# A change to a kernel

A Trainium2 kernel in Tile for eight cores. Each change is traced through the code before it is run; then its result is given, and at the end why.

## The inputs

From the reference program:

~~~python
kernel_name = 'mk_cond_resid_d2_seqx_r4_6ac99e'
_drawn_inputs = setup_float32
def setup_float32(seed: int=0):
    np.random.seed(seed)
    _w = jnp.asarray
    def _rec_inputs():
        import jax
        import jax.numpy as jnp
        _rk = jax.random.key(0)
        x = -0.000125 + 0.9999 * jax.random.normal(jax.random.fold_in(_rk, 1), (16, 256, 256), jnp.float32)
        _lenS = 256 - jax.random.randint(jax.random.fold_in(_rk, 7), (16,), 0, max(1, 256 // 4) + 1, jnp.int32)
        _lenS2 = 256 - jax.random.randint(jax.random.fold_in(_rk, 8), (16,), 0, max(1, 256 // 4) + 1, jnp.int32)
        cond_1024 = jax.random.uniform(jax.random.fold_in(_rk, 11), (16, 256), jnp.float32, 0.0, 0.999927)
        return (x, cond_1024)
    x, cond_1024 = _rec_inputs()
    def _L0_cond_setup():
        import jax, jax.numpy as jnp
        import numpy as np
        DT = 0.001
        key = jax.random.key(0)
        k1, k2 = jax.random.split(key)
        inputs = jax.random.normal(k1, (16, 512, 256), dtype=jnp.float32)
        initial_state = jax.random.uniform(k2, (16, 256), dtype=jnp.float32)
        return {'inputs': inputs, 'initial_state': initial_state}
    _L0_cond_all = _L0_cond_setup()
    _L0_cond_in = {k: v for k, v in _L0_cond_all.items() if k in ()}
    del _L0_cond_all
    def _L1_cond_setup():
        import jax, jax.numpy as jnp
        import numpy as np
        D, HS, HE, E, K = (256, 512, 256, 8, 2)
        B, T = (4, 256)
        N_SHARED = 1
        key = jax.random.key(0)
        ks = jax.random.split(key, 9)
        g = lambda k, shape, s: jax.random.normal(k, shape, jnp.float32) * s
        return {'x': g(ks[0], (B, T, D), 1.0), 't_emb': g(ks[1], (B, D), 1.0), 'router_W': g(ks[2], (2 * D, E), 0.01), 'router_bias': jnp.zeros((E,), jnp.float32), 'w1': g(ks[3], (D, HS), 0.02), 'w3': g(ks[4], (D, HS), 0.02), 'w2': g(ks[5], (HS, D), 0.02), 'W1e': g(ks[6], (E, D, HE), 0.02), 'W2e': g(ks[7], (E, HE, D), 0.02)}
    _L1_cond_all = _L1_cond_setup()
    _L1_cond_in = {k: v for k, v in _L1_cond_all.items() if k in ('router_W', 'router_bias', 'w1', 'w3', 'w2', 'W1e', 'W2e')}
    del _L1_cond_all
    return {'x': x, 'cond_1024': cond_1024, 'L1_cond_router_W': _L1_cond_in['router_W'], 'L1_cond_router_bias': _L1_cond_in['router_bias'], 'L1_cond_w1': _L1_cond_in['w1'], 'L1_cond_w3': _L1_cond_in['w3'], 'L1_cond_w2': _L1_cond_in['w2'], 'L1_cond_W1e': _L1_cond_in['W1e'], 'L1_cond_W2e': _L1_cond_in['W2e']}
def setup_float32(seed=0):
    import zlib
    import numpy as np
    out = dict(_drawn_inputs(seed))
    spreads = {'L1_cond_router_bias': (0.0, 0.646)}
    factors = {'L1_cond_router_W': 5.024, 'L1_cond_W1e': 4.891, 'L1_cond_W2e': 4.037}
    for name, (base, spread) in spreads.items():
        noise = np.random.default_rng([zlib.crc32(name.encode()), seed]).standard_normal(out[name].shape)
        drawn = base * np.exp(spread * noise) if base else spread * noise
        out[name] = jnp.asarray(drawn.astype(out[name].dtype))
    for name, factor in factors.items():
        out[name] = (out[name] * factor).astype(out[name].dtype)
    return out
def setup_inputs():
    return {k: jnp.asarray(v).astype(jnp.bfloat16) for k, v in setup_float32(0).items()}
~~~

## The kernel

This version passes the check below.

~~~python
from concourse import bass, mybir
import concourse.tile as tile
from concourse.libnrt import PhysicalAddress, get_dma_mask_from_physical
from concourse.replica_groups import logical_to_physical_core_id
BF = mybir.dt.bfloat16
F32 = mybir.dt.float32
I16 = mybir.dt.int16
I32 = mybir.dt.int32
ACTF = mybir.ActivationFunctionType
OP = mybir.AluOpType
AX = mybir.AxisListType
ET = mybir.EngineType
NB, T, D, HS, HE, E = 2, 256, 256, 512, 256, 8
THIRD = 1.0 / 3.0
NMIN = 4
DT = 0.001
FIX = float(2 ** 24)
def input_shard_spec():
    eight = ("core_a", "core_b", "hbm")
    return {"x": (eight, None, None), "cond_1024": (eight, None)}
def peer_of(arm, rank):
    lg = arm.logical - arm.logical % 8 + rank
    phys = logical_to_physical_core_id(lg, arm.node_id_4)
    pa = PhysicalAddress.from_phys(phys, node_id=arm.node_id_4)
    return pa, get_dma_mask_from_physical(arm.pa.phys, phys)
def kernel(tc, ins, outs):
    nc = tc.nc
    x, cond = ins["x"], ins["cond_1024"]
    rW, rb = ins["L1_cond_router_W"], ins["L1_cond_router_bias"]
    w1, w3, w2 = ins["L1_cond_w1"], ins["L1_cond_w3"], ins["L1_cond_w2"]
    W1e, W2e = ins["L1_cond_W1e"], ins["L1_cond_W2e"]
    out = outs[0]
    with (
        tc.sbuf_pool(name="cst", bufs=1) as cst,
        tc.sbuf_pool(name="wk", bufs=2) as wk,
        tc.psum_pool(name="ps", bufs=1) as ps,
        tc.manual_schedule(engines={ET.PE, ET.Activation, ET.DVE, ET.Pool}),
    ):
        x_sb = [cst.tile([128, 2, D], BF, name=f"x{b}") for b in range(NB)]
        crow = cst.tile([1, NB, D], BF, name="crow")
        rw_sb = cst.tile([128, 4, E], BF, name="rw_sb")
        rb_bf = cst.tile([128, E], BF, name="rb_bf")
        w1_sb = cst.tile([128, 2, HS], BF, name="w1_sb")
        w3_sb = cst.tile([128, 2, HS], BF, name="w3_sb")
        w2_sb = cst.tile([128, 4, D], BF, name="w2_sb")
        nc.sync.dma_start(out=x_sb[0][:], in_=x[0, :, :].rearrange("(j p) d -> p j d", p=128))
        nc.scalar.dma_start(out=crow[:].rearrange("o b d -> o (b d)"), in_=cond[:, :].rearrange("(o b) d -> o (b d)", o=1))
        nc.sync.dma_start(out=x_sb[1][:], in_=x[1, :, :].rearrange("(j p) d -> p j d", p=128))
        nc.sync.dma_start(out=rw_sb[:], in_=rW[:, :].rearrange("(k p) e -> p k e", p=128))
        nc.sync.dma_start(out=w1_sb[:], in_=w1[:, :].rearrange("(k p) h -> p k h", p=128))
        nc.sync.dma_start(out=w3_sb[:], in_=w3[:, :].rearrange("(k p) h -> p k h", p=128))
        nc.sync.dma_start(out=w2_sb[:], in_=w2[:, :].rearrange("(k p) h -> p k h", p=128))
        e1_all = cst.tile([128, E + 1, 2, HE], BF, name="e1_all")
        e2_all = cst.tile([128, E + 1, 2, D], BF, name="e2_all")
        for e in range(0, E, 4):
            nc.sync.dma_start(out=e1_all[:, e:e + 4, :, :], in_=W1e[e:e + 4, :, :].rearrange("e (k p) h -> p e k h", p=128))
        for e in range(0, E, 4):
            nc.sync.dma_start(out=e2_all[:, e:e + 4, :, :], in_=W2e[e:e + 4, :, :].rearrange("e (k p) h -> p e k h", p=128))
        ones = cst.tile([128, T], BF, name="ones")
        zer = cst.tile([128, 512], BF, name="zer")
        tri2 = cst.tile([128, T], BF, name="tri2")
        tri = tri2[:, 0:128]
        ident = cst.tile([128, 128], BF, name="ident")
        ident3 = cst.tile([128, 128], BF, name="ident3")
        warm = cst.tile([128, 1], F32, name="warm")
        nc.vector.memset(zer[:], 0.0)
        nc.gpsimd.memset(ones[:], 1.0)
        nc.gpsimd.affine_select(out=tri2[:], in_=ones[:], compare_op=OP.is_ge, fill=0.0, base=0,
                                pattern=[[1, T]], channel_multiplier=-1)
        nc.gpsimd.affine_select(out=ident[:], in_=tri, compare_op=OP.is_ge, fill=0.0, base=0,
                                pattern=[[-1, 128]], channel_multiplier=1)
        nc.gpsimd.tensor_scalar(out=ident3[:], in0=ident[:], scalar1=3.0, scalar2=None, op0=OP.mult)
        with nc.allow_non_contiguous_dma(reason="small"):
            nc.gpsimd.dma_start(out=rb_bf[:], in_=rb[:].partition_broadcast(128))
        selp = cst.tile([128, 4, 16], F32, name="selp")
        nc.gpsimd.memset(selp[:], -1e30)
        vt = cst.tile([128, 4, 8], F32, name="vt")
        nc.gpsimd.memset(vt[:], -1e30)
        rbf = cst.tile([128, E], F32, name="rbf")
        nc.scalar.activation(warm[:], zer[:, 0:1], ACTF.Silu)
        def warm_pe(n):
            for _ in range(n):
                nc.tensor.matmul(wps[:], lhsT=zer[:, 0:128], rhs=zer[:], start=True, stop=True)
        c_bf = cst.tile([128, 2, NB], BF, name="c_bf")
        xT = [cst.tile([128, 2, T], BF, name=f"xT{b}") for b in range(NB)]
        dFs = [cst.tile([128, 2, T], BF, name=f"dF{b}") for b in range(NB)]
        x1 = [cst.tile([128, 2, T], BF, name=f"x1_{b}") for b in range(NB)]
        wps = ps.tile([128, 512], F32, name="wps", tag="y", bufs=3)
        warm_pe(4)
        ini = cst.tile([128, 2, NB], F32, name="ini")
        I = [wk.tile([128, 2, T + 2], I32, name="I") for b in range(NB)]
        F = [wk.tile([128, 2, T + 2], I16, name="F") for b in range(NB)]
        rx = [wk.tile([128, 2, D], BF, name="rx") for b in range(NB)]
        def relu(b):
            for j in range(2):
                nc.vector.tensor_scalar(out=rx[b][:, j, :], in0=x_sb[b][:, j, :], scalar1=0.0, scalar2=None, op0=OP.max)
        def init_state():
            ci_ps = ps.tile([128, 2, NB], F32, name="ci_ps", tag="misc", bufs=1)
            for b in range(NB):
                for k in range(2):
                    nc.tensor.matmul(ci_ps[:, k, b:b + 1], lhsT=crow[:, b, k * 128:(k + 1) * 128], rhs=ones[0:1, 0:1],
                                     start=True, stop=True)
            nc.vector.tensor_scalar(out=ini[:], in0=ci_ps[:], scalar1=FIX, scalar2=None, op0=OP.mult)
            nc.gpsimd.tensor_scalar(out=c_bf[:], in0=ini[:], scalar1=1.0 / FIX, scalar2=None, op0=OP.mult)
            for b in range(NB):
                nc.vector.tensor_copy(I[b][:, :, 1:2], ini[:, :, b:b + 1])
        def cumsum(b):
            for k in range(2):
                S = ps.tile([128, 512], F32, name="S", tag="h", bufs=4)
                ks = slice(k * 128, (k + 1) * 128)
                nc.tensor.matmul(S[:, 0:T], lhsT=rx[b][:, 0, ks], rhs=tri2[:], start=True, stop=False)
                nc.tensor.matmul(S[:, 128:T], lhsT=rx[b][:, 1, ks], rhs=tri, start=False, stop=True)
                nc.scalar.activation(I[b][:, k, 2:T + 2], S[:, 0:T], ACTF.Identity, bias=ini[:, k, b:b + 1], scale=DT * FIX)
            xp = ps.tile([128, 2, 512], BF, name="xp", tag="y", bufs=3)
            for k in range(2):
                for j in range(2):
                    nc.tensor.transpose(xp[:, k, j * 128:(j + 1) * 128],
                                        x_sb[b][:, j, k * 128:(k + 1) * 128], ident[:])
            nc.scalar.copy(xT[b][:], xp[:, :, 0:T])
        def floors(b):
            hi = I[b][:].rearrange("p k t -> p (k t)").bitcast(I16).rearrange("p (k t h) -> p k t h", k=2, h=2)
            for k in range(2):
                nc.vector.tensor_scalar(out=F[b][:, k, 1:T + 2], in0=hi[:, k, 1:T + 2, 1], scalar1=-256, scalar2=None,
                                        op0=OP.bitwise_and)
        def spikes(b):
            dF = dFs[b]
            for k in range(2):
                nc.vector.tensor_tensor(out=dF[:, k, :], in0=F[b][:, k, 2:T + 2], in1=F[b][:, k, 1:T + 1], op=OP.subtract)
            for k in range(2):
                nc.vector.scalar_tensor_tensor(out=x1[b][:, k, :], in0=dF[:, k, :], scalar=1.0 / (256 * DT), in1=xT[b][:, k, :],
                                               op0=OP.mult, op1=OP.add)
        def router_c():
            nc.tensor.matmul(L[:], lhsT=zer[:, 0:128], rhs=zer[:, 0:4 * E], start=True, stop=False)
            for b in range(NB):
                for k in range(2):
                    nc.tensor.matmul(L[:, 2 * b:2 * b + 2, :], lhsT=c_bf[:, k, b:b + 1].to_broadcast([128, 128]),
                                     rhs=rw_sb[:, 2 + k, :].unsqueeze(1).to_broadcast([128, 2, E]), start=False, stop=False)
        def router_x(b):
            for j in range(2):
                for k in range(2):
                    nc.tensor.matmul(L[:, 2 * b + j, :], lhsT=xT[b][:, k, j * 128:(j + 1) * 128], rhs=rw_sb[:, k, :],
                                     start=False, stop=False)
        def router_sp(b):
            for j in range(2):
                for k in range(2):
                    for h in range(2):
                        nc.tensor.matmul(L[:, 2 * b + j, :], lhsT=dFs[b][:, k, j * 128:(j + 1) * 128], rhs=rws[:, h, k, :],
                                         start=False, stop=(b == 1 and j == 1 and k == 1 and h == 1))
        gT = [cst.tile([128, 4, T], BF, name=f"gT{b}") for b in range(NB)]
        acc = [cst.tile([128, 2, D], F32, name=f"acc{b}") for b in range(NB)]
        def up_mm(b, mp, between=None):
            a_ps = ps.tile([128, 2, T], F32, name="a_ps", tag="h", bufs=4)
            b_ps = ps.tile([128, 2, T], F32, name="b_ps", tag="h", bufs=4)
            for dst, w in ((a_ps, w1_sb), (b_ps, w3_sb)):
                if between and dst is b_ps:
                    between()
                for mm in range(2):
                    col = (mp * 2 + mm) * 128
                    for k in range(2):
                        nc.tensor.matmul(dst[:, mm, :], lhsT=w[:, k, col:col + 128], rhs=x1[b][:, k, :],
                                         start=(k == 0), stop=(k == 1))
            return b, mp, a_ps, b_ps
        def silu(u):
            b, mp, a_ps, b_ps = u
            sa = wk.tile([128, 2, T], BF, name="sa", bufs=4)
            nc.scalar.activation(sa[:], a_ps[:], ACTF.Silu)
            return b, mp, sa, b_ps
        def up(b, mp):
            return silu(up_mm(b, mp))
        def b_copy(u):
            b, mp, sa, b_ps = u
            bb = wk.tile([128, 2, T], BF, name="bb", bufs=3)
            nc.scalar.copy(bb[:], b_ps[:])
            return b, mp, sa, bb
        def glu(u):
            b, mp, sa, b_ps = u
            nc.vector.tensor_tensor(out=gT[b][:, 2 * mp:2 * mp + 2, :], in0=sa[:], in1=b_ps[:], op=OP.mult)
        def down(b, j, sh):
            js = slice(j * 128, (j + 1) * 128)
            for k4 in range(2):
                nc.tensor.matmul(sh[:, j, :], lhsT=gT[b][:, k4, js], rhs=w2_sb[:, k4, :], start=(k4 == 0), stop=False)
            for k in range(2):
                nc.tensor.matmul(sh[:, j, k * 128:(k + 1) * 128], lhsT=x1[b][:, k, js], rhs=ident3[:], start=False, stop=False)
            for k4 in range(2, 4):
                nc.tensor.matmul(sh[:, j, :], lhsT=gT[b][:, k4, js], rhs=w2_sb[:, k4, :], start=False, stop=(k4 == 3))
        def base(b, sh):
            nc.scalar.activation(acc[b][:], sh[:], ACTF.Copy, scale=THIRD)
        gt = cst.tile([128, 4, E], F32, name="gt")
        gs = cst.tile([128, 4, E], F32, name="gs")
        s = cst.tile([128, 4, E], F32, name="s")
        used = cst.tile([128, 4, E], BF, name="used")
        pidx = cst.tile([128, NB, E], I32, name="pidx")
        cs = cst.tile([128, NB, E], I32, name="cs")
        def sigmoid_pre():
            sl = cst.tile([128, 4, E], F32, name="sl")
            th = cst.tile([128, 4, E], F32, name="th")
            mn = cst.tile([128, 4, E], F32, name="mn")
            nc.vector.tensor_scalar(out=mn[:], in0=L[:], scalar1=-1.0, scalar2=None, op0=OP.min)
            rc = cst.tile([128, 4, E], F32, name="rc")
            nc.vector.tensor_copy(warm[:], iota8[:, 0:1])
            nc.vector.reciprocal(rc[:], mn[:])
            nc.scalar.activation(th[:], L[:], ACTF.Tanh, scale=0.5)
            nc.scalar.activation(sl[:], L[:], ACTF.Silu)
            return sl, th, rc
        def sigmoid_post(sl, th, rc):
            lo = cst.tile([128, 4, E], F32, name="lo")
            hi = cst.tile([128, 4, E], F32, name="hi")
            hm = cst.tile([128, 4, E], F32, name="hm")
            nc.vector.tensor_scalar(out=hi[:], in0=th[:], scalar1=0.5, scalar2=0.5, op0=OP.mult, op1=OP.add)
            nc.vector.tensor_tensor(out=lo[:], in0=sl[:], in1=rc[:], op=OP.mult)
            nc.vector.scalar_tensor_tensor(out=hm[:], in0=th[:], scalar=-0.6, in1=hi[:], op0=OP.is_ge, op1=OP.mult)
            nc.vector.tensor_tensor(out=s[:], in0=lo[:], in1=hm[:], op=OP.max)
        v8 = cst.tile([128, 4, 8], F32, name="v8")
        def select():
            nc.vector.tensor_tensor(out=selp[:, :, 0:E], in0=s[:],
                                    in1=rbf[:].unsqueeze(1).to_broadcast([128, 4, E]), op=OP.add)
            for i in range(4):
                nc.vector.max(out=v8[:, i, :], in_=selp[:, i, 0:E])
            nc.vector.tensor_tensor(out=used[:], in0=selp[:, :, 0:E], in1=v8[:, :, 1:2].to_broadcast([128, 4, E]), op=OP.is_ge)
        def count():
            cnt = ps.tile([128, NB, E], F32, name="cnt", tag="misc", bufs=1)
            uv = used[:].rearrange("p (b j) e -> p b j e", b=NB)
            for j in range(2):
                nc.tensor.matmul(cnt[:], lhsT=ones[:, 0:128], rhs=uv[:, :, j, :], start=(j == 0), stop=(j == 1))
            return cnt
        def slots(cnt, filler):
            un = cst.tile([128, NB, E], F32, name="un")
            le = cst.tile([128, NB, E, E], F32, name="le")
            nc.vector.tensor_scalar(out=un[:], in0=cnt[:], scalar1=0.5, scalar2=None, op0=OP.is_ge)
            filler()
            nc.vector.tensor_tensor_scan(out=cs[:].rearrange("p b e -> p (b e)"), data0=keep[:].rearrange("p b e -> p (b e)"),
                                         data1=un[:].rearrange("p b e -> p (b e)"), initial=0.0, op0=OP.mult, op1=OP.add)
            nc.vector.tensor_tensor(out=le[:], in0=cs[:].unsqueeze(2).to_broadcast([128, NB, E, E]),
                                    in1=iota8[:].unsqueeze(1).unsqueeze(3).to_broadcast([128, NB, E, E]), op=OP.is_le)
            with nc.allow_low_precision(reason="counts"):
                nc.vector.tensor_reduce(out=pidx[:], in_=le[:], axis=AX.X, op=OP.add)
        rep = cst.tile([128, 4, 16], F32, name="rep")
        def exact_mask():
            nc.vector.tensor_copy(vt[:, :, 0:2], v8[:, :, 0:2])
            for i in range(4):
                nc.vector.match_replace(out=rep[:, i, :], in_to_replace=vt[:, i, :], in_values=selp[:, i, :], imm_value=1e30)
        mask = cst.tile([128, 4, E], F32, name="mask")
        sm = cst.tile([128, 4, E], F32, name="sm")
        den = cst.tile([128, 4], F32, name="den")
        rd = cst.tile([128, 4], F32, name="rd")
        half = cst.tile([128, 4], F32, name="half")
        def gates_a():
            nc.vector.scalar_tensor_tensor(out=sm[:], in0=rep[:, :, 0:E], scalar=1e30, in1=s[:], op0=OP.is_equal, op1=OP.mult)
            nc.gpsimd.tensor_scalar(out=mask[:], in0=rep[:, :, 0:E], scalar1=1e30, scalar2=None, op0=OP.is_equal)
            nc.vector.tensor_reduce(out=den[:], in_=sm[:], axis=AX.X, op=OP.add)
            nc.gpsimd.tensor_scalar(out=half[:], in0=den[:], scalar1=1e-9, scalar2=0.5 * THIRD, op0=OP.is_le, op1=OP.mult)
            nc.gpsimd.tensor_tensor(out=mask[:], in0=mask[:], in1=half[:].unsqueeze(2).to_broadcast([128, 4, E]), op=OP.mult)
            nc.vector.tensor_scalar(out=rd[:], in0=den[:], scalar1=3.0, scalar2=3e-9, op0=OP.mult, op1=OP.add)
        def gates_b():
            nc.vector.reciprocal(rd[:], rd[:])
            nc.vector.scalar_tensor_tensor(out=rd[:], in0=den[:], scalar=1e-9, in1=rd[:], op0=OP.is_gt, op1=OP.mult)
        def gates_c():
            nc.vector.tensor_tensor(out=gt[:], in0=sm[:], in1=rd[:].unsqueeze(2).to_broadcast([128, 4, E]), op=OP.mult)
            nc.vector.tensor_tensor(out=gt[:], in0=gt[:], in1=mask[:], op=OP.add)
        oh = cst.tile([128, NB, E, E], F32, name="oh")
        go = cst.tile([128, 4, E, E], F32, name="go")
        def one_hot():
            nc.vector.tensor_tensor(out=oh[:], in0=pidx[:].unsqueeze(3).to_broadcast([128, NB, E, E]),
                                    in1=iota8[:].unsqueeze(1).unsqueeze(1).to_broadcast([128, NB, E, E]), op=OP.is_equal)
        def slot_gates(b):
            bs = slice(2 * b, 2 * b + 2)
            nc.vector.tensor_tensor(out=go[:, bs, :, :], in0=gt[:, bs, :].unsqueeze(2).to_broadcast([128, 2, E, E]),
                                    in1=oh[:, b, :, :].unsqueeze(1).to_broadcast([128, 2, E, E]), op=OP.mult)
            nc.vector.tensor_reduce(out=gs[:, bs, :], in_=go[:, bs, :, :], axis=AX.X, op=OP.add)
        o_sb = [[cst.tile([128, D], BF, name=f"o{b}{j}") for j in range(2)] for b in range(NB)]
        recv = [[cst.tile([128, 8, D], BF, name=f"r{b}{j}") for j in range(2)] for b in range(NB)]
        ov = out.rearrange("(r b) (j p) d -> b j p r d", b=NB, p=128)
        hT = [[cst.tile([128, 2, T], BF, name=f"hT{b}{i}") for i in range(E)] for b in range(NB)]
        def mm1(b, i, bank, pieces=1):
            h_ps = hb[bank]
            for mm in range(2):
                for k in range(2):
                    nc.tensor.matmul(h_ps[:, mm, :], lhsT=e1_all[:, bass.ds(regs[b][i], 1), k, mm * 128:(mm + 1) * 128],
                                     rhs=x1[b][:, k, :], start=(k == 0), stop=(k == 1))
            for q in range(pieces):
                ts = slice(q * T // pieces, (q + 1) * T // pieces)
                nc.scalar.activation(hT[b][i][:, :, ts], h_ps[:, :, ts], ACTF.Gelu)
        def mm2(b, i, js, final, bank):
            y_ps = yb[bank]
            for j in js:
                for k in range(2):
                    nc.tensor.matmul(y_ps[:, j, :], lhsT=hT[b][i][:, k, j * 128:(j + 1) * 128],
                                     rhs=e2_all[:, bass.ds(regs[b][i], 1), k, :], start=(k == 0), stop=(k == 1))
            for j in js:
                dst = o_sb[b][j][:] if final else acc[b][:, j, :]
                nc.vector.scalar_tensor_tensor(out=dst, in0=y_ps[:, j, :], scalar=gs[:, 2 * b + j, i:i + 1],
                                               in1=acc[b][:, j, :], op0=OP.mult, op1=OP.add)
        def exchange(b):
            for arm in tc.SwitchCoreId([ET.Pool, ET.SP], n=256):
                r = arm.logical % 8
                if r != 0:
                    pa, mask_ = peer_of(arm, 0)
                    for j in range(2):
                        cc.remote_dma(recv[b][j][:, r, :], o_sb[b][j][:], remote_sem=cc.sems[2 * b + j],
                                      pid=pa.pnc, routing_id=pa.rid, dma_engine_mask=mask_)
                else:
                    inc = 0
                    for q in range(1, 8):
                        ph = logical_to_physical_core_id(arm.logical + q, arm.node_id_4)
                        inc += get_dma_mask_from_physical(ph, arm.pa.phys).bit_count()
                    if b == 0:
                        cc.wait_entry_barrier(synchronizes=[t[:] for rr in recv for t in rr])
                    for j in range(2):
                        nc.sync.dma_start(out=ov[b, j, :, 0, :], in_=o_sb[b][j][:])
                    for j in range(2):
                        cc.wait_inc(cc.sems[2 * b + j], inc, acquire=[recv[b][j][:]])
                        nc.sync.dma_start(out=ov[b, j, :, 1:8, :], in_=recv[b][j][:, 1:8, :])
        relu(0)
        init_state()
        rws = cst.tile([128, 2, 2, E], BF, name="rws")
        nc.gpsimd.tensor_scalar(out=rws[:, 0, :, :], in0=rw_sb[:, 0:2, :], scalar1=1.0 / (256 * DT), scalar2=None, op0=OP.mult)
        rwf = cst.tile([128, 2, E], F32, name="rwf")
        nc.gpsimd.tensor_scalar(out=rwf[:], in0=rw_sb[:, 0:2, :], scalar1=1.0 / (256 * DT), scalar2=None, op0=OP.mult)
        nc.gpsimd.tensor_tensor(out=rws[:, 1, :, :], in0=rwf[:], in1=rws[:, 0, :, :], op=OP.subtract)
        nc.gpsimd.tensor_copy(rbf[:], rb_bf[:])
        keep = cst.tile([128, NB, E], F32, name="keep")
        nc.gpsimd.memset(keep[:], 1.0)
        nc.gpsimd.memset(keep[:, 1, 0:1], 0.0)
        nc.gpsimd.memset(e1_all[:, E, :, :], 0.0)
        nc.gpsimd.memset(e2_all[:, E, :, :], 0.0)
        iota8 = cst.tile([128, E], F32, name="iota8")
        nc.gpsimd.iota(iota8[:], pattern=[[1, E]], base=0, channel_multiplier=0, allow_small_or_imprecise_dtypes=True)
        L = ps.tile([128, 4, E], F32, name="L", tag="misc", bufs=1)
        relu(1)
        cumsum(0)
        cumsum(1)
        floors(0)
        spikes(0)
        router_c()
        router_x(0)
        router_sp(0)
        u00 = b_copy(up(0, 0))
        floors(1)
        spikes(1)
        router_x(1)
        router_sp(1)
        u01 = up_mm(0, 1)
        pre = sigmoid_pre()
        u01 = b_copy(silu(u01))
        sigmoid_post(*pre)
        u10 = b_copy(up(1, 0))
        select()
        u11 = b_copy(up(1, 1))
        nc.scalar.activation(warm[:], zer[:, 0:1], ACTF.Gelu)
        glu(u00)
        glu(u01)
        cnt = count()
        sh0 = ps.tile([128, 2, D], F32, name="sh", tag="y", bufs=3)
        down(0, 0, sh0)
        down(0, 1, sh0)
        base(0, sh0)
        slots(cnt, lambda: glu(u10))
        sh1 = ps.tile([128, 2, D], F32, name="sh1", tag="misc", bufs=1)
        glu(u11)
        down(1, 0, sh1)
        for e in (0, 4):
            nc.tensor.matmul(sh1[:, 1, 0:1], lhsT=e1_all[:, e, 0, 0:128], rhs=ones[:, 0:1], start=True, stop=True)
        reason = "counts of at most 8 experts"
        _, flat = nc.values_load_multi_w_load_instructions(pidx[0:1, :, :].rearrange("o b e -> o (b e)"), engines=(ET.PE,), min_val=0,
                                                           max_val=E, skip_runtime_bounds_check_because=reason)
        regs = [flat[0:E], flat[E:2 * E]]
        exact_mask()
        gates_a()
        gates_b()
        one_hot()
        gates_c()
        slot_gates(0)
        slot_gates(1)
        hb = [ps.tile([128, 2, T], F32, name="h_ps", tag="h", bufs=4) for _ in range(4)]
        yb = [ps.tile([128, 2, D], F32, name="y_ps", tag="y", bufs=3) for _ in range(3)]
        with tc.collective(replica_groups=[list(range(8))],
                           shared_outs=[recv[b][j][:] for b in range(NB) for j in range(2)], sems=4) as cc:
            def tail0(n):
                mm1(1, 0, 3)
                mm2(0, n - 1, (0, 1), True, (n - 1) % 3)
                mm1(1, 1, n % 3)
            def chain0(i):
                if i == E:
                    return tail0(E)
                with tc.If(nv[0] >= i + 1) as cmp:
                    mm1(0, i, i % 3)
                    mm2(0, i - 1, (0, 1), False, (i - 1) % 3)
                    chain0(i + 1)
                with cmp.Else():
                    tail0(i)
            def half(i, j, final=False):
                mm2(1, i, (j,), final, (3 + 2 * i + j) % 4)
            def bank1(i):
                return (i + 1) % 4
            def last1(i):
                if i > 1:
                    mm1(1, i, bank1(i), 2)
                half(i - 1, 0)
                if i > 1:
                    half(i - 2, 1)
                half(i, 0, True)
                half(i - 1, 1)
                half(i, 1, True)
            def chain1(i):
                if i == E - 1:
                    return last1(i)
                with tc.If(nv[1] >= i + 2) as cmp:
                    if i > 1:
                        mm1(1, i, bank1(i))
                    half(i - 1, 0)
                    if i > 1:
                        half(i - 2, 1)
                    chain1(i + 1)
                with cmp.Else():
                    last1(i)
            mm1(0, 0, 0)
            down(1, 1, sh1)
            base(1, sh1)
            mm1(0, 1, 1)
            _, nv = nc.values_load_multi_w_load_instructions(cs[0:1, :, E - 1], engines=mybir.ALL_ENGINES, min_val=2, max_val=E,
                                                             skip_runtime_bounds_check_because=reason)
            for t, e in zip((hb[2], hb[3], yb[0], yb[1], yb[2]), (0, 4, 0, 4, 0)):
                nc.tensor.matmul(t[:, 0, 0:1], lhsT=e2_all[:, e, 0, 0:128], rhs=zer[:, 0:1], start=True, stop=True)
            mm2(0, 0, (0, 1), False, 0)
            yb.append(ps.tile([128, 2, D], F32, name="y_ps3", tag="misc", bufs=1))
            nc.tensor.matmul(yb[3][:, 0, 0:1], lhsT=zer[:, 0:128], rhs=zer[:, 0:1], start=True, stop=True)
            for i in range(2, NMIN):
                mm1(0, i, i % 3)
                mm2(0, i - 1, (0, 1), False, (i - 1) % 3)
            chain0(NMIN)
            exchange(0)
            for i in range(1, NMIN - 1):
                if i > 1:
                    mm1(1, i, bank1(i))
                half(i - 1, 0)
                if i > 1:
                    half(i - 2, 1)
            chain1(NMIN - 1)
            exchange(1)
~~~

## The check

Each version is built for the chip and then run in the instruction-level simulator with its race detector on. The run must end, and the outputs must be finite and agree with the reference within bounds. A version can fail by a data race, a semaphore race, a deadlock, NaN or inf, wrong values, a read of memory that it has not written, or a refusal by the build. The simulator fills memory that was never written with NaN and refuses most reads of bytes that still belong to an earlier tile. Tile gives a tile its slot at its first write; tiles of one tag take their slots in the order in which the code first writes them, while other ready work may be reordered; a deadlock over slots is found when the kernel is built.

## Change 1, to the kernel above

~~~diff
--- before.py
+++ after.py
@@ -151,14 +151,20 @@
         def up_mm(b, mp, between=None):
             a_ps = ps.tile([128, 2, T], F32, name="a_ps", tag="h", bufs=4)
             b_ps = ps.tile([128, 2, T], F32, name="b_ps", tag="h", bufs=4)
-            for dst, w in ((a_ps, w1_sb), (b_ps, w3_sb)):
-                if between and dst is b_ps:
-                    between()
-                for mm in range(2):
-                    col = (mp * 2 + mm) * 128
-                    for k in range(2):
-                        nc.tensor.matmul(dst[:, mm, :], lhsT=w[:, k, col:col + 128], rhs=x1[b][:, k, :],
-                                         start=(k == 0), stop=(k == 1))
+            def one(dst, w, mm, k):
+                col = (mp * 2 + mm) * 128
+                nc.tensor.matmul(dst[:, mm, :], lhsT=w[:, k, col:col + 128], rhs=x1[b][:, k, :], start=(k == 0), stop=(k == 1))
+            a, c = (a_ps, w1_sb), (b_ps, w3_sb)
+            one(*a, 0, 0)
+            one(*c, 0, 0)
+            one(*a, 0, 1)
+            one(*a, 1, 0)
+            one(*a, 1, 1)
+            one(*c, 0, 1)
+            if between:
+                between()
+            one(*c, 1, 0)
+            one(*c, 1, 1)
             return b, mp, a_ps, b_ps
         def silu(u):
             b, mp, a_ps, b_ps = u
@@ -223,13 +229,14 @@
             for j in range(2):
                 nc.tensor.matmul(cnt[:], lhsT=ones[:, 0:128], rhs=uv[:, :, j, :], start=(j == 0), stop=(j == 1))
             return cnt
-        def slots(cnt, filler):
+        def slots(cnt, filler, filler2):
             un = cst.tile([128, NB, E], F32, name="un")
             le = cst.tile([128, NB, E, E], F32, name="le")
             nc.vector.tensor_scalar(out=un[:], in0=cnt[:], scalar1=0.5, scalar2=None, op0=OP.is_ge)
             filler()
             nc.vector.tensor_tensor_scan(out=cs[:].rearrange("p b e -> p (b e)"), data0=keep[:].rearrange("p b e -> p (b e)"),
                                          data1=un[:].rearrange("p b e -> p (b e)"), initial=0.0, op0=OP.mult, op1=OP.add)
+            filler2()
             nc.vector.tensor_tensor(out=le[:], in0=cs[:].unsqueeze(2).to_broadcast([128, NB, E, E]),
                                     in1=iota8[:].unsqueeze(1).unsqueeze(3).to_broadcast([128, NB, E, E]), op=OP.is_le)
             with nc.allow_low_precision(reason="counts"):
@@ -345,16 +352,16 @@
         sigmoid_post(*pre)
         u10 = b_copy(up(1, 0))
         select()
-        u11 = b_copy(up(1, 1))
+        cnt = []
+        u11 = up_mm(1, 1, lambda: cnt.append(count()))
+        u11 = b_copy(silu(u11))
         nc.scalar.activation(warm[:], zer[:, 0:1], ACTF.Gelu)
         glu(u00)
-        glu(u01)
-        cnt = count()
+        slots(cnt[0], lambda: glu(u01), lambda: glu(u10))
         sh0 = ps.tile([128, 2, D], F32, name="sh", tag="y", bufs=3)
         down(0, 0, sh0)
         down(0, 1, sh0)
         base(0, sh0)
-        slots(cnt, lambda: glu(u10))
         sh1 = ps.tile([128, 2, D], F32, name="sh1", tag="misc", bufs=1)
         glu(u11)
         down(1, 0, sh1)
~~~

### Trace

1. Hunks in order.
   - `up_mm`: the eight matmuls of each call are reissued as a00, c00, a01, a10, a11, c01, optional `between()`, c10, c11. This touches `a_ps` and `b_ps` (tag "h", 4 slots), `w1_sb`, `w3_sb` and `x1[b]`.
   - `slots`: a third parameter `filler2` is called between the scan (`cs`) and `le`.
   - Main sequence, first part: `count()` moves into `up_mm(1, 1, ...)`, handed out through the list `cnt`. It touches `cnt` (tag "misc", 1 slot) and `used`.
   - Main sequence, second part: `slots(cnt[0], ...)` moves ahead of `sh0`, with `glu(u01)` and `glu(u10)` as fillers. It touches `un`, `cs`, `le`, `pidx`, `gT`, and the `sa` and `bb` slots.

2. Does the interleaving break accumulation? `a_ps` and `b_ps` are each [128, 2, 256] fp32, so 2 × 256 × 4 = 2048 bytes, one whole bank each. The Trainium skill's PSUM page says a first matmul clears the written bits of its entire 2 KiB bank on the quadrants it writes, and that two groups open at once in the same bank and quadrant cannot both begin with such a first matmul without losing partial sums.
   - Bank of a: a00 (start), a01 (stop), a10 (start), a11 (stop). The mm=0 group has finished both k before mm=1 clears the bits, and nothing is added to mm=0 after that.
   - Bank of c: c00 (start), c01 (stop), c10 (start), c11 (stop). The same holds.
   - c00 falls between a00 and a01, but it clears the other bank. Groups are open together only across banks, so each sum is complete.

3. Are all eight products still present? The pairs (mm, k) for a are 00, 01, 10, 11, and likewise for c. `col = (mp * 2 + mm) * 128` gives 0 and 128 for mp=0, and 256 and 384 for mp=1, as before. `one(*a, 0, 0)` unpacks to dst, w, mm, k in that order. The flags are `start=(k == 0)` and `stop=(k == 1)`.

4. Can earlier claiming of the b slot jam tag "h"? First writes of the tag run S×4 (slots 0 to 3), then u00 a=0 b=1, u01 a=2 b=3, u10 a=0 b=1, u11 a=2 b=3, then `hb`. Within one call a00 still precedes c00, so that order is unchanged.
   - u00: c00 waits for the second `S` to be read by its Identity activation, which was issued in `cumsum(0)`.
   - u10: c00 waits for `b_copy(u00)`, which stands in the ACT order before anything of u10.
   - u11: c00 waits for `b_copy(u01)`. ACT reaches it after Tanh and Silu on `L`, then `silu(u01)`. None of those needs a u11 matmul; `L` is complete with `router_sp(1)`, earlier on PE.
   - c00 is now second rather than fifth on PE, so PE may stall sooner for the slot or for the `w3_sb` DMA. Neither depends on later PE work, so that costs time only.

5. `count()` inside u11: is `used` written, and can PE block for ever? `select()` is issued on DVE before `up_mm(1, 1, ...)`, and its `used` write is the read operand of the count matmuls, so the name has a producer. `select` needs `s` from `sigmoid_post`, which needs `th` and `sl` from ACT, `rc` from DVE, and `rbf` and `selp` from Pool. Nothing in that chain needs c10, c11 or any u11 output. PE waits at count, then goes on.

6. Slot of `cnt` in "misc": the order is `ci_ps`, `L`, `cnt`, `sh1`, `y_ps3`. `cnt` needs `L` free. Its readers are `mn` (DVE), `th` and `sl` (ACT), all in `sigmoid_pre`, traced before u10. `sh1` needs `cnt` free; its one reader is `un`, now issued earlier than before. `sh1` is first written in `down(1, 0, sh1)`, still after `cnt`. No reordering within the tag.
   - Does count's `start=(j == 0)` disturb the open c tile? It clears the "misc" bank only, and c01 has already closed its group by then.

7. Python binding: `cnt = []` sits in `kernel`, the lambda appends to it, and `cnt[0]` is read after `up_mm` returned, so the list has one entry. Inside `count` and `slots`, `cnt` is local. `up()` passes no `between`, so the other three calls skip it, and `if between` is met exactly once.

8. The `bb` ring has three slots with four users: u00, u01, u10, u11. `b_copy(u11)` on ACT must wait for `glu(u00)` on DVE, which is traced after it. Does the new DVE order close a cycle? DVE: `select`, `glu(u00)`, `un`, `glu(u01)`, scan, `glu(u10)`, `le`, reduce, `glu(u11)`.
   - `glu(u00)` needs `sa` and `bb` of u00 only, both produced early on ACT.
   - It precedes `un`, so it does not wait even for `cnt`. Had it followed `un`, `un` would still wait only for PE's count, which does not need ACT's u11 copy.
   - `glu(u11)` waits for `b_copy(u11)`, which waits for `glu(u00)`, earlier on DVE. The chain ends.
   - `sa` has four slots for four users, so no reuse arises.

9. Fillers: `u01` and `u10` are four-tuples of (b, mp, sa, bb) by then. `glu(u01)` writes `gT[0][:, 2:4, :]` and `glu(u10)` writes `gT[1][:, 0:2, :]`. `down(0, ...)` reads all of `gT[0]` and is traced after `glu(u00)` and `glu(u01)`. `down(1, 0, sh1)` comes after `glu(u10)` and `glu(u11)`. All four run once; the deleted plain `glu(u01)` and old `slots` call are replaced, not duplicated.

10. New neighbours on DVE: the scan writes `cs`, then `glu(u10)`, then `le` reads `cs`. A same-engine read after write needs a wait by the Trainium skill's vector page; the semaphores are generated from the tile accesses, which list `cs` in both. All operands start at partition 0, so the two-input quadrant hazard does not arise. `un` reads one PSUM input, which is legal. `keep` and `iota8` are written by Pool before `cumsum`.

11. `base(0, sh0)` is now traced after `slots`, but it runs on ACT and reads only `sh0` (tag "y", after `wps` and both `xp`). `pidx` and `cs` are still written before the register loads. No tile is added, so space is unchanged.

12. Weighing: no fault was found. The riskiest new access is c00 issued amid the a group, closed by `b_ps = ps.tile([128, 2, T], F32, ...)`, a bank of its own. Next is the `count()` stall inside u11, closed by `select()` being issued ahead and needing nothing from u11. The forecast is that this version builds and agrees with the reference.

Verdict before the run: it passes the check (chance of passing: 94 in 100).

### Result

The version passed the check.

## Why change 1 passed

A near version read memory that it had not written, or went out of bounds:

~~~text
concourse.bass_interp.WorkerFailure: Worker process crashed during simulation: 1 (exit code 1), 2 (exit code 1), 3 (exit code 1), 4 (exit code 1), 5 (exit code 1), 6 (exit code 1), 7 (exit code 1), 8 (exit code 1)
Worker 1 raised RuntimeError: Attempt to read data for sbuf tensor gT0_163 (id: 39) accessed memory that's uninitialized
(The other workers' errors are in this exception's `raised`, and on stderr.)
~~~

From that version to this one:

~~~diff
--- before.py
+++ after.py
@@ -358,9 +358,9 @@
         nc.scalar.activation(warm[:], zer[:, 0:1], ACTF.Gelu)
         glu(u00)
+        slots(cnt[0], lambda: glu(u01), lambda: glu(u10))
         sh0 = ps.tile([128, 2, D], F32, name="sh", tag="y", bufs=3)
         down(0, 0, sh0)
         down(0, 1, sh0)
         base(0, sh0)
-        slots(cnt[0], lambda: glu(u01), lambda: glu(u10))
         sh1 = ps.tile([128, 2, D], F32, name="sh1", tag="misc", bufs=1)
         glu(u11)
~~~

The easiest place to break was the point where `slots` is called, because `glu(u01)` now reaches DVE only through it as `filler`. `glu(u01)` is the sole writer of `gT[0][:, 2:4, :]`, and `down(0, j, sh0)` reads those bytes in its last loop, `for k4 in range(2, 4)`, as `lhsT=gT[b][:, k4, js]`.

The line that keeps it right is `slots(cnt[0], lambda: glu(u01), lambda: glu(u10))` standing before `down(0, 0, sh0)`. Dependencies are formed from accesses in the order the code issues them, so a read issued before its writer has no producer to wait for.

The near version had that same line after `base(0, sh0)`. There `glu(u00)` had filled k4 of 0 and 1 only, and the matmuls for k4 of 2 and 3 read bytes never written. The message names `gT0_163`, the tile `gT0`, as uninitialized; the first reader is likely `down(0, 0, sh0)`, though the message gives no instruction.

In the kernel before the change a plain `glu(u01)` stood ahead of `down`, so the later `slots` call did no harm.

The split accumulation holds too: `a_ps` and `b_ps` each fill one 2 KiB bank, and the Trainium skill's PSUM page limits a first matmul's clearing to its own bank.

On a chip. No chip run of this version is shown, and a pass in the simulator leaves that open.

The trace in hindsight. The forecast was right. Step 9 decided it: `glu(u01)` writes `gT[0][:, 2:4, :]` and `down(0, ...)` is "traced after `glu(u00)` and `glu(u01)`", which is exactly what the near version lacked. Step 12 did not rank this as the riskiest access, choosing c00 and the `count()` stall instead.

Step 10 holds where it says `keep` and `iota8` are written "before `cumsum`": the code order is `keep`, `iota8`, `L`, `relu(1)`, `cumsum(0)`. Step 7 gives a reason that covers only two of its three other calls: `up_mm(0, 1)` is called directly, not through `up()`, though it passes no `between` either, so the conclusion stands.

The pass settles the doubts of steps 4, 5 and 8 about a stall or cycle among tag "h", `bb` and `count()`, in the build and simulator.

To carry over. When a producer is moved into a callback of another routine, find where that routine is called and check that the call stands before the first read of every byte the callback writes.
